# A change to a kernel

A Trainium2 kernel in raw Bass. Each change is traced through the code before it is run; then its result is given, and at the end why.

## The inputs

The reference program's inputs, by name, type and shape:

~~~text
x: float32 [16, 128, 256]
ctx_1024: float32 [16, 128, 256]
g_xattn: float32 [1]
g_ffn: float32 [1]
L0_xattn_ln_g: float32 [256]
L0_xattn_ln_b: float32 [256]
L0_xattn_cln_g: float32 [256]
L0_xattn_cln_b: float32 [256]
L0_xattn_Wq: float32 [256, 1024]
L0_xattn_Wkv: float32 [256, 128]
L0_xattn_Wo: float32 [1024, 256]
L0_xattn_Wff1: float32 [256, 2048]
L0_xattn_Wff2: float32 [1024, 256]
L0_ffn_gate_w: float32 [8, 256]
L0_ffn_up_w: float32 [8, 256, 256]
L0_ffn_up_b: float32 [8, 256]
L0_ffn_down_w: float32 [8, 256, 256]
L0_ffn_down_b: float32 [8, 256]
L0_ffn_sh_up_w: float32 [256, 256]
L0_ffn_sh_up_b: float32 [256]
L0_ffn_sh_down_w: float32 [256, 256]
L0_ffn_sh_down_b: float32 [256]
~~~

## The kernel

This version passes the check below. Parts that the changes do not touch are left out, as marked.

~~~python
from contextlib import ExitStack
import numpy as np
import concourse.bass as bass
from concourse import mybir
F32 = mybir.dt.float32
F32R = mybir.dt.float32r
I32 = mybir.dt.int32
ALU = mybir.AluOpType
ACT = mybir.ActivationFunctionType
AX = mybir.AxisListType
P = 128
NB, D = 16, 256
H, DH = 16, 64
FF = 1024
NE, HID = 8, 256
KT = D // P
NG = NB // 2
GT = 2 * P
NU = 8
# ... lines 20 to 31 left out
def mix_index(name, g, first, last):
    if g is None:
        return MIX_PRO.index(name)
    if first:
        return len(MIX_PRO) + MIX_FIRST.index(name)
    base = len(MIX_PRO) + len(MIX_FIRST) - len(MIX_MID)
    return g * len(MIX_MID) + (base + (MIX_LAST if last else MIX_MID).index(name))
def ln_base(call):
    return call * LN_STEPS
def mix_bank(name, g, first, last):
    if g is None or first:
# ... lines 43 to 51 stand in the diff
PARK_FROM = 2
PARK_STEPS = (2, 4, 5, 7)
STEPS = 4
ST = 4 * P
TPS = ST // P
# ... lines 57 to 76 left out
def program(nc, x, ctx_in, g_xattn, g_ffn, ln_g, ln_b, cln_g, cln_b, Wq, Wkv, Wo, Wff1, Wff2,
            gate_w, up_w, up_b, down_w, down_b, sh_up_w, sh_up_b, sh_down_w, sh_down_b, out):
    stack = ExitStack()
    with stack:
        def sb(name, shape, dt=F32):
            return stack.enter_context(nc.sbuf_tensor(name, shape, dt))
        def sem(name):
            return stack.enter_context(nc.semaphore(name))
# ... lines 85 to 87 left out
        wkv = [sb("wkv_h", [P, KT, P], F32R), sb("wkv_l", [P, KT, P], F32R)]
# ... lines 89 to 94 left out
        gw_t = gate_t[:, 0:4 * NE].rearrange("p (a k e) -> p a k e", a=2, k=KT)
        gw = [[gate_t[:, (KT * a + k) * NE:(KT * a + k) * NE + P] for k in range(KT)] for a in range(2)]
        ones, before = gate_t[:, 4 * NE:4 * NE + P], gate_t[:, 4 * NE + P:4 * NE + 2 * P]
        chosen = gate_t[:, 4 * NE + 2 * P:4 * NE + 2 * P + 3 * NE]
        stage = sb("stage", [P, 2, 1024])
        ident = sb("ident", [P, P])
        NROW = 5 + NE
        cols = sb("cols", [P, KT, NROW])
# ... lines 103 to 111 left out
        cnT, xnT, uT = [[acts[:, 512 * i:512 * (i + 1)].rearrange("p (k n) -> p k n", k=2) for i in (n, n + 1)]
# ... lines 113 to 126 left out
        th = sb("th", [P, GT])
        kvT = th
        u1 = sb("u1", [P, GT])
        uf = sb("uf", [P, GT])
# ... lines 131 to 137 left out
        spare = sb("spare", [P, 4 * ROW + 8])
# ... lines 139 to 208 left out
        hh = q_t.rearrange("p a m n -> p (a m n)").rearrange("p (s a m n) -> p s a m n", s=2, a=2, m=KT)
        hf = norm_probs.rearrange("p s (m n) -> p s m n", m=KT)
# ... lines 211 to 214 left out
        bank = [stack.enter_context(nc.psum_tensor(f"bank{i}", [P, 512], F32)) for i in range(8)]
        sc_ps, t_ps, pv_ps, out_ps, mix_ps = bank[0:2], bank[2], bank[3], bank[4], bank[5:8]
# ... lines 217 to 226 left out
        kv_hi_done = sem("kv_hi_done")
        chunk_hi_done = sem("chunk_hi_done")
        chunk_split_done = [sem(f"chunk_split_done{n}") for n in range(NCA)]
        ring_hi_done = sem("ring_hi_done")
        ring_ready = sem("ring_ready")
# ... lines 232 to 240 left out
        gw_done = sem("gw_done")
        gates_done = sem("gates_done")
        mix_filled = sem("mix_filled")
        mix_freed = sem("mix_freed")
# ... lines 245 to 249 left out
        cnT_ready = sem("cnT_ready")
# ... lines 251 to 267 left out
        tanh_done = sem("tanh_done")
        u1_done = sem("u1_done")
        uh_done = sem("uh_done")
        u_ready = sem("u_ready")
        ff2_done = sem("ff2_done")
# ... lines 273 to 297 left out
        gathered = [sem(f"gathered{i}") for i in range(4)]
        gT_filled = sem("gT_filled")
# ... lines 300 to 309 left out
        y_added = [sem(f"y_added{i}") for i in range(4)]
        up_filled = sem("up_filled")
# ... lines 312 to 318 stand in the diff
        written = sem("written")
        stored = sem("stored")
        block = stack.enter_context(nc.Block())
        def buffer(n):
            if n < NCA:
                i = n % NSTAGE
                return (stage[:, i, :] if i < 2 else spare[:, 0:1024] if i == 2 else slow_stage), i
# ... lines 326 to 332 left out
        def runs(t):
            return 0 <= t < TILES
# ... lines 335 to 347 left out
        def chunk_loads(n):
            s, _ = buffer(n)
            if n >= NCA:
                c = n - NCA
                s = s.rearrange("p (m k n) -> p m k n", m=2, k=KT)
                pair = (sh_up_w, sh_down_w) if c == 0 else (up_w[c - 1], down_w[c - 1])
# ... lines 354 to 360 left out
            if name.startswith("ff1"):
                src = Wff1.rearrange("(k p) (h n) -> p k h n", p=P, h=2)[:, :, :, 256 * i:256 * i + 256]
                dst = s.rearrange("p (k h n) -> p k h n", k=KT, h=2)
                return [(dst[:, k], src[:, k]) for k in range(KT)]
            w = Wff2 if name.startswith("ff2") else Wo
            return [(s.rearrange("p (k n) -> p k n", k=4), w.rearrange("(k p) n -> p k n", p=P)[:, 4 * i:4 * i + 4, :])]
        def stage_value(n):
            parks = 32 * (NG - 2) if n >= NCA and buffer(n)[1] == 0 else 0
# ... lines 369 to 376 stand in the diff
            return rows[2 + TPS * j:2 + TPS * j + TPS].rearrange("b p d -> p b d")
        def halves(bank_ap, two):
            return bank_ap[:, :].rearrange("p (a n) -> p a n", a=two)
        @block.sync
        def _(sp):
            def load_x(g):
                sp.dma_start(xs[:, 2 * g:2 * g + 2, :], x[2 * g:2 * g + 2].rearrange("b p d -> p b d")
                             ).then_inc(x_in[g], 16)
            def load_ctx(g):
                if g > 0:
                    sp.wait_ge(cnorm_done, g)
                sp.dma_start(ct[:, :, :], ctx_in[2 * g:2 * g + 2].rearrange("b p d -> p b d")
                             ).then_inc(ctx_loaded, 16)
            def load_chunk(n):
                buf = buffer(n)[1]
                before = [m for m in range(n) if buffer(m)[1] == buf]
                if before:
                    split(sp, before[-1])
                for dst, src in chunk_loads(n):
# ... lines 396 to 406 stand in the diff
            load_ctx(2)
            load_chunk(NCA)
            split(sp, 8)
            split(sp, 9)
            for g in range(1, NG - 1):
                if g > 1:
                    sp.wait_ge(park_stored, 32 * (g - 1))
# ... lines 414 to 419 left out
                sp.wait_ge(park_lo, 4 * g)
                for i, part in enumerate(park_parts):
                    sp.dma_start(parked[e - PARK_FROM, :, i::2, :],
                                 part.bitcast(F32).rearrange("p (m k) n -> p m (k n)", m=2)).then_inc(park_stored, 16)
            sp.wait_ge(park_stored, 32 * (NG - 2))
            for c in (1, 2):
                load_chunk(NCA + c)
            sp.wait_ge(pad_done, 3)
            sp.wait_ge(starts_done, 1)
# ... lines 429 to 445 left out
            sp.wait_ge(wo_done, NG * NU)
            sp.wait_ge(bias_stored, 16)
            sp.wait_ge(down_sums_stored, 16)
# ... lines 449 to 454 left out
            def load_tile(t):
                unit = units.pop(t)
                sp.dma_start(rows_g[:, t % 4, :], by_tile[bass.ds(unit, 1)].rearrange("a p n -> p (a n)")
                             ).then_inc(gathered[t % 4], 16)
            by_tile = slot_rows.rearrange("(a p) n -> a p n", p=P)
            sp.wait_ge(dn_freed, USE_DOWN[0] + 2)
            sp.dma_start(tiles_of(out, 0), xs[:, 0:TPS, :]).then_inc(written, 16)
            sp.wait_ge(tables_done, 1)
            units = {t: tile_unit(t) for t in range(4)}
            sp.wait_ge(routed, 64 * (NG + 1))
            for t in range(TILES):
                if t >= 4:
                    units[t] = tile_unit(t)
                    sp.wait_ge(meta_ready, t - 3)
                load_tile(t)
            sp.wait_ge(written, 16)
        @block.gpsimd
        def _(pool):
            pool.memset(ident[:, :], 0.0).then_inc(ident_done, 1)
# ... lines 474 to 484 left out
            pool.iota(token_step, [[0, 2]], base=GT, channel_multiplier=0)
            pool.memset(before.bitcast(F32), 1.0).then_inc(sort_consts, 1)
            pool.wait_ge(sort_consts, 1)
            pool.affine_select(out=before, in_=before.bitcast(F32), compare_op=ALU.is_gt, fill=0.0,
# ... lines 489 to 499 stand in the diff
                                   ).then_inc(ready, 1)
            def expert_lo(c):
                src, dst = expert_split(c)
                pool.wait_ge(ring_hi_done, c + 1)
                for m in range(2):
                    for k in range(KT):
                        done = pool.tensor_tensor(dst[:, 2 * m + 1, k], src[:, m, k], dst[:, 2 * m, k].bitcast(F32),
                                                  ALU.subtract)
                done.then_inc(ring_ready, 1)
# ... lines 509 to 511 left out
            def iteration(g, first=False, last=False):
                for s in range(NU):
                    u = g * NU + s
                    pool.wait_ge(rden_done, u + 1)
                    pool.tensor_tensor(pr[:, s % 2], pr[:, s % 2],
                                       rden[:, s % 2, :].unsqueeze(2).broadcast_to((P, 4, P)),
                                       ALU.mult).then_inc(probs_ready, 1)
# ... lines 519 to 524 stand in the diff
                        pool.wait_ge(token_done, g + 1)
# ... lines 526 to 528 left out
                    if s == 5 and not first:
                        pool.wait_ge(routed, g * 64)
                        pool.tensor_tensor(tokens, tokens, token_step.unsqueeze(2).broadcast_to((P, 2, NE)), ALU.add
# ... lines 532 to 534 left out
                    if s in PARK_STEPS and not first and not last:
                        k = PARK_STEPS.index(s)
                        pool.wait_ge(park_hi, g * 4 + (k - 3))
                        pool.tensor_tensor(park_parts[1][:, k], park_src[:, k], park_parts[0][:, k].bitcast(F32),
                                           ALU.subtract).then_inc(park_lo, 1)
# ... lines 540 to 559 left out
                    if s == 4 and last:
                        pool.wait_ge(pad_done, 3)
                        for i in range(4):
                            r = slice(32 * i, 32 * i + 32)
# ... lines 564 to 570 stand in the diff
                    transposed_lo(xnT, g * 2 + 4, xnT_ready)
# ... lines 572 to 575 left out
            split_lo(2)
# ... lines 577 to 583 stand in the diff
            iteration(NG - 1, last=True)
# ... lines 585 to 593 left out
                send(xrow_last, k)
# ... lines 595 to 605 stand in the diff
            pool.wait_ge(stored, 16 * (TPS - 1))
            for t in range(TILES):
# ... lines 608 to 623 left out
                pool.indirect_dma_start(out_rows, bass.IndirectOffsetOnAxis(ap=meta[:, t, 0:1].bitcast(I32), axis=0),
                                        ys[:, at:at + D], None, compute_op=ALU.add).then_inc(y_added[t % 4], 16)
# ... lines 626 to 628 left out
        def _(act):
# ... lines 630 to 638 left out
            def keys_hi(g, first, last):
# ... lines 640 to 643 left out
                act.activation(kvT[:, :], b[:, 0:GT], ACT.Copy).then_inc(kvT_done, 1)
# ... lines 645 to 648 left out
            def values_hi(g, first, last):
                b = mix_ps[mix_bank("V", g, first, last)]
                act.wait_ge(mix_filled, mix_index("V", g, first, last) + 1)
                if g is not None:
                    act.wait_ge(pv_filled, g * NU + NU)
                act.activation(vv[0][:, :, DH:2 * DH], turned_values(b), ACT.Copy).then_inc(vh_done, 1)
            def queries_hi(pair, g, first, last):
                b = mix_ps[mix_bank(f"QP{pair}", g, first, last)]
                act.wait_ge(mix_filled, mix_index(f"QP{pair}", g, first, last) + 1)
                act.activation(q[0][:, 2 * pair:2 * pair + 2, :], halves(b, 2), ACT.Copy).then_inc(qh_done, 1)
            def attended_hi(u, very_first):
# ... lines 660 to 662 left out
                act.activation(oT[0][:, :, :], attended, ACT.Copy).then_inc(oh_done, 1)
            def probs_hi(u, very_first):
                act.wait_ge(pT_filled, u + 1)
# ... lines 666 to 679 stand in the diff
                        attended_hi(u - 2, first and s == 2)
                    if s < NU:
# ... lines 682 to 686 left out
                        for h in range(4):
# ... lines 688 to 706 stand in the diff
                        act.activation(park_parts[0][:, k], park_src[:, k], ACT.Copy).then_inc(park_hi, 1)
# ... lines 708 to 711 left out
                    if s == 5 and not first:
                        act.wait_ge(x1norm_done, g)
                        act.wait_ge(routed, g * 64)
                        act.activation(xrow[:, :, 0:D], xn[:, 0:2, :], ACT.Copy).then_inc(row_copied, 1)
# ... lines 716 to 719 left out
                    if s == 4 and not first:
                        act.wait_ge(mix_filled, mix_index("X1T", g, first, last) + 1)
# ... lines 722 to 731 left out
            def x1_hi(g, b):
                act.activation(xmT[0][:, :, bass.ds(g * GT, GT)], halves(b, KT), ACT.Copy).then_inc(xmh_done, 1)
# ... lines 734 to 736 left out
            def expert_hi(c):
                src, dst = expert_split(c)
                landed(act, NCA + c)
                act.activation(dst[:, 0::2], src, ACT.Copy).then_inc(ring_hi_done, 1)
            def split_hi(n):
                src, hi, _ = chunk_split(n)
                landed(act, n)
                act.activation(hi, src, ACT.Copy).then_inc(chunk_hi_done, 1)
            split_hi(1)
            split_hi(2)
            act.wait_ge(gates_loaded, 32)
# ... lines 748 to 760 stand in the diff
                iteration(g)
            iteration(NG - 1, last=True)
            def hidden_hi(step):
                def activate(m):
                    act.wait_ge(up_filled, step * KT + m + 1)
                    if step >= 2:
                        act.wait_ge(h_ready, (step - 2) * KT + m + 1)
                    act.activation(hf[:, step % 2, m, :], up_ps[2 * (step % 2) + m][:, :], ACT.Silu, bias=cols[:, m, 4:5]
                                   ).then_inc(silu_done, 1)
                def high_part(m):
                    act.wait_ge(silu_done, step * KT + m + 1)
                    if m == 0 and step >= 2:
                        act.wait_ge(dn_filled, USE_DOWN[step - 2] + 1)
                    act.activation(hh[:, step % 2, 0, m, :], hf[:, step % 2, m, :], ACT.Copy).then_inc(hh_done, 1)
# ... lines 775 to 790 left out
            def tile_step(t, c):
# ... lines 792 to 798 left out
                if runs(t - 3):
# ... lines 800 to 803 left out
                    act.activation(ys[:, (n % RING) * D:(n % RING) * D + D], y_biased[(c + 1) % 2], ACT.Copy,
                                   scale=meta[:, n, 1:2]).then_inc(y_copied, 1)
# ... lines 806 to 810 left out
        def _(dve):
# ... lines 812 to 875 left out
            def keys_lo(g, first, last, gn):
# ... lines 877 to 886 left out
                done.then_inc(mix_freed, 1)
                if g is not None and not first:
                    dve.wait_ge(mix_freed, mix_index("K", g, first, last) + 1)
            def values_lo(g, first, last, gn):
                b = mix_ps[mix_bank("V", g, first, last)]
                dve.wait_ge(vh_done, gn + 1)
                dve.tensor_tensor(vv[1][:, :, DH:2 * DH], turned_values(b), vv[0][:, :, DH:2 * DH].bitcast(F32),
                                  ALU.subtract).then_inc(mix_freed, 1)
            def queries_lo(pair, g, first, last, gn):
                b = mix_ps[mix_bank(f"QP{pair}", g, first, last)]
# ... lines 897 to 906 stand in the diff
            dve.wait_ge(zeros_done, 1)
# ... lines 908 to 913 left out
            dve.wait_ge(cols_filled, 1)
# ... lines 915 to 945 stand in the diff
                                  ).then_inc(o_ready, 1)
            def x1_lo(g, b):
                at = bass.ds(g * GT, GT)
                dve.wait_ge(xmh_done, g + 1)
                return dve.tensor_tensor(xmT[1][:, :, at], halves(b, KT), xmT[0][:, :, at].bitcast(F32), ALU.subtract)
            def iteration(g, first=False, last=False):
                call = g + 1
                lo, hi = 4 if last else 0, 4 if first else 6
                at_step = 0
                def small_steps(count):
                    nonlocal at_step
                    for at_step in range(at_step, at_step + count):
# ... lines 958 to 963 stand in the diff
                        dve.wait_ge(scores_filled, u + 1)
                        if not (first and s < 2):
# ... lines 966 to 971 stand in the diff
                        if not last:
                            dve.wait_ge(ctx_loaded, g * 16 + 32)
                        small_steps(2)
# ... lines 975 to 995 left out
                    if s == 6 and not first:
                        take_logits(g - 1, mix_ps[mix_bank("GL", g, first, last)]).then_inc(mix_freed, 1)
                        dve.wait_ge(mix_freed, mix_index("GL", g, first, last) + 1)
# ... lines 999 to 1005 left out
                    if s < NU:
                        dve.wait_ge(exp_done, u + 1)
# ... lines 1008 to 1013 stand in the diff
                        dve.wait_ge(pTh_done, u)
                        dve.tensor_tensor(pT[1][:, :], t_ps[:, :], pT[0][:, :].bitcast(F32), ALU.subtract
                                          ).then_inc(pT_ready, 1)
                    if s == 5 and not first:
                        dve.wait_ge(mix_filled, mix_index("GL", g, first, last) + 1)
# ... lines 1019 to 1038 stand in the diff
                        choose(g - 1)
                        choice_total(g - 1)
# ... lines 1041 to 1092 left out
            def hot_choices(n):
                dve.wait_ge(route_step, n * ROUTE_STEPS + 3)
                dve.tensor_tensor(hot, top_e.unsqueeze(3).broadcast_to((P, 2, 2, NE)),
                                  iota_e.unsqueeze(1).unsqueeze(1).broadcast_to((P, 2, 2, NE)), ALU.is_equal
                                  ).then_inc(route_step, 1)
# ... lines 1098 to 1161 left out
            def hidden_lo(step, ms=(0, 1)):
                for m in ms:
                    dve.wait_ge(hh_done, step * KT + m + 1)
                    dve.tensor_tensor(hh[:, step % 2, 1, m, :], hf[:, step % 2, m, :], hh[:, step % 2, 0, m, :].bitcast(F32),
                                      ALU.subtract).then_inc(h_ready, 1)
            def add_shared(j, pairs_of=(0, 1)):
                for pair in pairs_of:
                    use = USE_DOWN[j] + pair
                    at = xs[:, TPS * j + 2 * pair:TPS * j + 2 * pair + 2, :]
                    dve.wait_ge(dn_filled, use)
                    dve.wait_ge(dn_freed, use)
                    dve.scalar_tensor_tensor(at, halves(dn_ps[use % 4], 2), gates[:, 1:2], at, ALU.mult, ALU.add
                                             ).then_inc(dn_freed, 1)
# ... lines 1175 to 1238 left out
            token_ranks(gl[:, GT + 2 * NE:]).then_inc(dn_freed, 1)
# ... lines 1240 to 1244 left out
            add_shared(0)
            hidden_lo(2)
            dve.wait_ge(pad_done, 3)
# ... lines 1248 to 1257 stand in the diff
                nonlocal experts_of
                w, k = divmod(max(t - 2, 0), WINDOW)
                k += min(t - 2, 0)
# ... lines 1261 to 1266 stand in the diff
                    dve.wait_ge(bias_in, 32)
                if runs(t):
                    e = dve.snap((experts_of >> (SHIFT * (k + 2))) & (NE - 1))
                    dve.wait_ge(tile_up_filled, t + 1)
                    dve.tensor_tensor(biased[c % 2][:, :], bank[2 + c % 2][:, 0:HID], up_bias[:, bass.ds(e * HID, HID)],
                                      ALU.add).then_inc(tile_biased, 1)
                if runs(t + 2):
                    dve.wait_ge(xgh_done, t + 3)
                    dve.tensor_tensor(xg[1][:, c % 2], halves(bank[c % 2], 4)[:, 0:2, :], xg[0][:, c % 2].bitcast(F32),
                                      ALU.subtract).then_inc(xg_ready, 1)
                if runs(t - 1):
                    dve.wait_ge(hTh_done, t)
                    dve.tensor_tensor(hsT[1][(c + 1) % 2][:, :, :], halves(bank[4 + (c + 1) % 2], 4)[:, 0:2, :],
                                      hsT[0][(c + 1) % 2][:, :, :].bitcast(F32), ALU.subtract).then_inc(hT_ready, 1)
                if t == -1:
# ... lines 1282 to 1290 stand in the diff
                    dve.wait_ge(tile_down_filled, t - 1)
                    if t > TILES:
                        dve.wait_ge(y_copied, t - 3)
                    dve.tensor_tensor(y_biased[c % 2], bank[6 + c % 2][:, 0:D], down_bias[:, bass.ds(e * D, D)],
                                      ALU.add).then_inc(down_biased, 1)
            tile_loop(tile_step)
        @block.tensor
        def _(pe):
# ... lines 1299 to 1302 left out
            def mix(name, g, first, last):
                n = mix_index(name, g, first, last)
                if not (isinstance(n, int) and n < 3):
                    pe.wait_ge(mix_freed, n - 2)
# ... lines 1307 to 1313 left out
            def norm_T(name, g, first, last, gn):
# ... lines 1315 to 1317 left out
                transposes(b, xn[:, 0:2] if isx else xn[:, 2:4]).then_inc(mix_filled, 1)
            def keys(g, first, last, gn):
                b = mix("K", g, first, last)
                if g is not None and not first:
                    count_choices(b[:, GT:], g - 1).then_inc(ranks_filled, 1)
                pe.wait_ge(cnT_ready, gn + 1)
                for k in range(KT):
                    done = matmul3(b[:, 0:GT], [w[:, k, :] for w in wkv], [t[:, k, :] for t in cnT], k == 0, k == KT - 1)
                done.then_inc(mix_filled, 1)
            def values(g, first, last, gn):
# ... lines 1328 to 1330 left out
                    done = pe.transpose(b[:, i * P:(i + 1) * P], kvT[:, i * P:(i + 1) * P], ident[:, :])
                done.then_inc(mix_filled, 1)
# ... lines 1333 to 1338 stand in the diff
                        done = matmul3(b[:, i * GT:(i + 1) * GT], [w[:, k, m * P:(m + 1) * P] for w in wq],
                                       [t[:, k, :] for t in xnT], k == 0, k == KT - 1)
                done.then_inc(mix_filled, 1)
            def logits(b, g):
                for k in range(KT):
                    done = matmul3(b[:, 0:GT], [w[k] for w in gw],
# ... lines 1345 to 1369 left out
            def project(u, s, last_of_group):
# ... lines 1371 to 1377 left out
                for m in range(2):
                    done = pe.matmul(at, oT[1][:, m, :], wo[0][:, 2 * (s // 2) + m, :], start=False,
# ... lines 1380 to 1388 stand in the diff
                        pe.wait_ge(exp_done, u - 1)
                    if s in (0, 2):
                        n = (mix_index("KV"[s // 2], None, False, False) if first
                             else mix_index(f"QP{s // 2}", g - 1, False, False))
                        pe.wait_ge(mix_freed, n + 1)
                    if s in (4, 6):
                        pe.wait_ge(mix_freed, mix_index(f"QP{s // 2}", g, first, last) + 1)
# ... lines 1396 to 1413 left out
                for s in range(NU + 2):
# ... lines 1415 to 1427 left out
                    if s == 4 and not first:
                        b = mix("X1T", g, first, last)
                        pe.wait_ge(x1norm_done, g)
                        transposes(b, xn[:, 0:2]).then_inc(mix_filled, 1)
                    if s == 5 and not first:
                        gl = mix("GL", g, first, last)
                        pe.wait_ge(gw_done, 2)
                        pe.wait_ge(mix_freed, mix_index("X1T", g, first, last) + 1)
                        logits(gl, g - 1).then_inc(mix_filled, 1)
# ... lines 1437 to 1442 left out
                    if s == NU and last:
                        count_choices(mix("RK", g, first, last)[:, GT:], g - 1).then_inc(ranks_filled, 1)
                    if s == NU:
                        attend(u - 2, s, False)
                    if 1 <= s <= NU:
                        pe.wait_ge(probs_ready, u)
                        if not (first and s == 1):
                            pe.wait_ge(pT_ready, u - 1)
                        for h in range(4):
# ... lines 1452 to 1458 stand in the diff
                        for b in range(2):
                            for n, w in enumerate(wf2):
                                pe.matmul(out_ps[:, b * D:(b + 1) * D], uT[0][:, (s - 1) % 2, b * P:(b + 1) * P],
                                          w[:, s - 1, :], start=s == 1 and b == 0 and n == 0, stop=False,
                                          skip_group_check=True)
                        pe.wait_ge(u_ready, u)
# ... lines 1465 to 1467 left out
                        done.then_inc(ff2_done, 1)
# ... lines 1469 to 1486 left out
            for k in range(KT):
                done = pe.transpose(bank[0][:, k * NROW:(k + 1) * NROW], rows[:, k * P:(k + 1) * P],
                                    ident[0:NROW, 0:NROW])
# ... lines 1490 to 1492 left out
            keep_busy(12)
# ... lines 1494 to 1501 stand in the diff
            keys(None, False, False, 0)
# ... lines 1503 to 1511 left out
            def shared_up(j, parts=((0, 0), (0, 1), (1, 0), (1, 1))):
                for m, k in parts:
# ... lines 1514 to 1516 left out
                                   [t[:, k, j * ST:(j + 1) * ST] for t in xmT], k == 0, k == KT - 1)
# ... lines 1518 to 1527 stand in the diff
                    for k in range(KT):
                        done = matmul3(b, [hh[:, j % 2, a, k, t * P:(t + 1) * P] for a in range(2)],
                                       [shared[:, 2 + a, k, 0:D] for a in range(2)], k == 0, k == KT - 1)
                    if t % 2 == 1:
                        done.then_inc(dn_filled, 1)
# ... lines 1533 to 1544 left out
            pe.wait_ge(mix_freed, len(MIX_PRO) + len(MIX_FIRST) + (NG - 2) * len(MIX_MID) + len(MIX_LAST))
# ... lines 1546 to 1551 left out
            shared_down(0, (0,))
            pe.wait_ge(lgt_done, NG)
            turn_logits(gl, lgT_last)
            shared_down(0, (1, 2))
            count_choices(gl[:, GT + 2 * NE:], NG - 1).then_inc(ranks_filled, 1)
            shared_down(0, (3,))
# ... lines 1558 to 1566 stand in the diff
                k += min(t - 2, 0)
                if t == -2:
                    pe.wait_ge(silu_done, KT * (TPS - 1))
                if t == 0:
                    pe.wait_ge(silu_done, KT * TPS)
                    pe.wait_ge(ring_ready, NPOS)
# ... lines 1573 to 1625 left out
~~~

## The check

Each version is built for the chip and then run in the instruction-level simulator with its race detector on. The run must end, and the outputs must be finite and agree with the reference within bounds. A version can fail by a data race, a semaphore race, a deadlock, NaN or inf, wrong values, a read of memory that it has not written, or a refusal by the build. The simulator fills memory that was never written with NaN and refuses most reads of bytes that still belong to an earlier tile.

## Change 1, to the kernel above

~~~diff
--- before.py
+++ after.py
@@ -43,9 +43,10 @@
         return mix_index(name, g, first, last) % 3
     return (len(MIX_PRO) + len(MIX_FIRST) + (MIX_LAST if last else MIX_MID).index(name)) % 3
 CHUNKS_A = ["wkv", "wq0", "wq1", "ff1_0", "ff2_0", "wo_0", "ff1_1", "ff1_2", "ff2_1", "wo_1", "ff1_3"]
-EARLY = 6
 CHUNK_SLOT = {0: [6], 1: [7], 2: [8], 3: [9], 4: [10]}
-LO_ON_POOL = (2, 4, 5, 6, 7, 8, 9, 10)
+LO_ON_POOL = (2, 4, 5, 7, 8, 9, 10)
+HI_ORDER = (1, 2, 3, 4, 6, 5, 7, 8, 9, 10)
+LO_PARTS = {1: 2, 2: 2, 4: 4}
 NSTAGE = 4
 NCA = len(CHUNKS_A)
 NPOS = 3
@@ -312,7 +313,6 @@
         silu_done = sem("silu_done")
         hh_done = sem("hh_done")
         h_ready = sem("h_ready")
-        last_h_ready = sem("last_h_ready")
         dn_filled = sem("dn_filled")
         gl_filled = sem("gl_filled")
         dn_freed = sem("dn_freed")
@@ -369,8 +369,11 @@
             return 16 * sum(len(chunk_loads(m)) for m in range(n + 1) if buffer(m)[1] == buffer(n)[1]) + parks
         def landed(eng, n):
             eng.wait_ge(stage_full[buffer(n)[1]], stage_value(n))
-        def split(eng, n):
-            eng.wait_ge(chunk_split_done[n] if n < NCA else ring_ready, 1 if n < NCA else n - NCA + 1)
+        def split(eng, n, part=None):
+            if n >= NCA:
+                eng.wait_ge(ring_ready, n - NCA + 1)
+            else:
+                eng.wait_ge(chunk_split_done[n], LO_PARTS.get(n, 1) if part is None else part)
         def turned_values(b):
             return b[:, 0:2 * P].rearrange("p (i n) -> p i n", i=2)[:, :, DH:P]
         def tiles_of(rows, j):
@@ -396,11 +399,14 @@
                     sp.dma_start(dst, src).then_inc(stage_full[buf], 16)
             load_ctx(0)
             load_x(0)
-            for n in range(NCA):
+            for n in range(5):
                 load_chunk(n)
-                if n == EARLY - 1:
-                    load_ctx(1)
-                    load_x(1)
+            load_chunk(6)
+            load_ctx(1)
+            load_x(1)
+            load_chunk(5)
+            for n in range(7, NCA):
+                load_chunk(n)
             for g in range(2, NG):
                 load_x(g)
             sp.dma_start(bias_copy[0], up_b).then_inc(bias_stored, 16)
@@ -489,11 +495,12 @@
                                base=0, pattern=[[1, P]], channel_multiplier=-1).then_inc(sort_consts, 1)
             def split_lo(n):
                 src, hi, lo = chunk_split(n)
-                pool.wait_ge(chunk_hi_done, n)
+                pool.wait_ge(chunk_hi_done, HI_ORDER.index(n) + 1)
                 for i in range(4):
                     src_i, hi_i, lo_i = [t[:, i] if len(t.shape) == 3 else t[:, 256 * i:256 * i + 256] for t in (src, hi, lo)]
                     done = pool.tensor_tensor(lo_i, src_i, hi_i.bitcast(F32), ALU.subtract)
-                done.then_inc(chunk_split_done[n], 1)
+                    if (i + 1) % (4 // LO_PARTS.get(n, 1)) == 0:
+                        done.then_inc(chunk_split_done[n], 1)
             def transposed_lo(dst, count, ready):
                 pool.wait_ge(tfh_done, count)
                 pool.tensor_tensor(dst[1][:, :, :], tf[:, :, :], dst[0][:, :, :].bitcast(F32), ALU.subtract
@@ -519,6 +526,8 @@
                     pool.wait_ge(uh_done, u + 1)
                     pool.tensor_tensor(uT[1][:, s % 2, :], uf[:, :], uT[0][:, s % 2, :].bitcast(F32),
                                        ALU.subtract).then_inc(u_ready, 1)
+                    if first and s == 0:
+                        split_lo(5)
                     if s == 0 and not first:
                         pool.wait_ge(slots_done, g)
                         pool.wait_ge(row_copied, g)
@@ -564,7 +573,7 @@
                             pool.dma_start(out[0, r, :], pad_row[r, 0:D]).then_inc(y_added[i], 16)
                     if s in (4, 5) and last:
                         expert_lo(s - 4)
-                    if first:
+                    if first and s > 0:
                         for n in CHUNK_SLOT.get(s, []):
                             split_lo(n)
                 if not last:
@@ -577,7 +586,6 @@
             pool.wait_ge(down_sums_done, 1)
             pool.dma_start(bias_copy[1], down_rows).then_inc(down_sums_stored, 16)
             split_lo(4)
-            split_lo(5)
             iteration(0, first=True)
             with pool.Fori(1, NG - 1) as g:
                 iteration(g)
@@ -595,11 +603,6 @@
             def store_tiles(j):
                 pool.wait_ge(dn_freed, USE_DOWN[j] + 2)
                 pool.dma_start(tiles_of(out, j), xs[:, TPS * j:TPS * j + TPS, :]).then_inc(stored, 16)
-            for m in range(KT):
-                step = TPS - 1
-                pool.wait_ge(hh_done, step * KT + m + 1)
-                pool.tensor_tensor(hh[:, step % 2, 1, m, :], hf[:, step % 2, m, :], hh[:, step % 2, 0, m, :].bitcast(F32),
-                                   ALU.subtract).then_inc(last_h_ready, 1)
             for j in range(1, TPS):
                 store_tiles(j)
             pool.wait_ge(written, 16)
@@ -666,14 +669,26 @@
                 if not very_first:
                     act.wait_ge(pv_filled, u)
                 act.activation(pT[0][:, :], t_ps[:, :], ACT.Copy).then_inc(pTh_done, 1)
+            def hidden_high(s, g, first, last):
+                u = g * NU + s
+                act.wait_ge(mix_freed, mix_index(f"FF{s}", g, first, last) + 1)
+                if not (first and s < 2):
+                    act.wait_ge(ff2_done, u - 1)
+                act.activation(uT[0][:, s % 2, :], uf[:, :], ACT.Copy).then_inc(uh_done, 1)
+            def hidden_tanh(s, g, first, last):
+                u = g * NU + s
+                b = mix_ps[mix_bank(f"FF{s}", g, first, last)]
+                act.wait_ge(mix_filled, mix_index(f"FF{s}", g, first, last) + 1)
+                if not (first and s == 0):
+                    act.wait_ge(u1_done, u)
+                act.activation(th[:, :], b[:, GT:2 * GT], ACT.Tanh, scale=0.5).then_inc(tanh_done, 1)
             def iteration(g, first=False, last=False):
                 for s in range(NU + 2):
                     u = g * NU + s
-                    if 1 <= s <= NU:
-                        act.wait_ge(mix_freed, mix_index(f"FF{s - 1}", g, first, last) + 1)
-                        if not (first and s < 3):
-                            act.wait_ge(ff2_done, u - 2)
-                        act.activation(uT[0][:, (s - 1) % 2, :], uf[:, :], ACT.Copy).then_inc(uh_done, 1)
+                    if 1 <= s <= NU and not (first and s == 1):
+                        hidden_high(s - 1, g, first, last)
+                    if first and s == 0:
+                        hidden_tanh(s, g, first, last)
                     if s == NU + 1 and last:
                         expert_hi(2)
                     if s >= 2:
@@ -688,19 +703,17 @@
                             done = act.activation(pr[:, s % 2, h, :], sc_ps[s % 2][:, h * P:(h + 1) * P], ACT.Exp,
                                                   bias=nmax[:, s % 2, h:h + 1], accum_out=den[:, s % 2, h:h + 1])
                         done.then_inc(exp_done, 1)
+                    if first and s == 0:
+                        hidden_high(s, g, first, last)
                     if first:
-                        for n in CHUNK_SLOT.get(s, []):
+                        for n in [5] if s == 0 else CHUNK_SLOT.get(s, []):
                             split_hi(n)
                     if s == NU and not last:
                         transposed_hi("TXx", g, first, last, xnT[0])
                     if 1 <= s <= NU:
                         probs_hi(u - 1, first and s == 1)
-                    if s < NU:
-                        b = mix_ps[mix_bank(f"FF{s}", g, first, last)]
-                        act.wait_ge(mix_filled, mix_index(f"FF{s}", g, first, last) + 1)
-                        if not (first and s == 0):
-                            act.wait_ge(u1_done, u)
-                        act.activation(th[:, :], b[:, GT:2 * GT], ACT.Tanh, scale=0.5).then_inc(tanh_done, 1)
+                    if s < NU and not (first and s == 0):
+                        hidden_tanh(s, g, first, last)
                     if s in PARK_STEPS and not first and not last:
                         k = PARK_STEPS.index(s)
                         act.wait_ge(stage_full[0], g * 32 + stage_value(8))
@@ -748,13 +761,16 @@
             act.activation(gates[:, :], gates_in[:, :], ACT.Tanh).then_inc(gates_done, 1)
             transposed_hi("TXx", None, False, False, xnT[0])
             split_hi(3)
+            landed(act, 0)
+            act.activation(wkv[0][:, :, :], stage[:, 0, 0:KT * P].rearrange("p (k n) -> p k n", k=KT), ACT.Copy
+                           ).then_inc(kv_hi_done, 1)
             transposed_hi("TXc", None, False, False, cnT[0])
             queries_hi(0, None, False, False)
             queries_hi(1, None, False, False)
             keys_hi(None, False, False)
             values_hi(None, False, False)
             split_hi(4)
-            split_hi(5)
+            split_hi(6)
             iteration(0, first=True)
             act.sem_inc(row_copied, 1)
             with act.Fori(1, NG - 1) as g:
@@ -897,10 +913,23 @@
                 dve.wait_ge(qh_done, gn * 4 + (pair + 1))
                 dve.tensor_tensor(q[1][:, 2 * pair:2 * pair + 2, :], halves(b, 2),
                                   q[0][:, 2 * pair:2 * pair + 2, :].bitcast(F32), ALU.subtract).then_inc(mix_freed, 1)
-            def early_lo(n):
+            def early_lo(n, part=0):
                 src, hi, lo = chunk_split(n)
-                dve.wait_ge(chunk_hi_done, n)
+                dve.wait_ge(chunk_hi_done, HI_ORDER.index(n) + 1)
+                if n == 1:
+                    src, hi, lo = [t[:, 512 * part:512 * part + 512] for t in (src, hi, lo)]
                 dve.tensor_tensor(lo, src, hi.bitcast(F32), ALU.subtract).then_inc(chunk_split_done[n], 1)
+            def gate_parts():
+                gate_cols = cols[:, :, 5:NROW]
+                dve.tensor_copy(gw_t[:, 0], gate_cols).then_inc(gw_done, 1)
+                dve.wait_ge(gw_done, 1)
+                dve.tensor_tensor(gw_t[:, 1], gate_cols, gw_t[:, 0].bitcast(F32), ALU.subtract).then_inc(gw_done, 1)
+            def key_weights():
+                landed(dve, 0)
+                kv = stage[:, 0, 0:KT * P].rearrange("p (k n) -> p k n", k=KT)
+                dve.wait_ge(kv_hi_done, 1)
+                dve.tensor_tensor(wkv[1][:, :, :], kv, wkv[0][:, :, :].bitcast(F32), ALU.subtract
+                                  ).then_inc(chunk_split_done[0], 1)
             for t in (*kz, *vv):
                 last = dve.memset(t[:].bitcast(F32), 0.0)
             last.then_inc(zeros_done, 1)
@@ -915,31 +944,23 @@
             dve.tensor_copy(cols[:, :, :], bank[0][:, 0:KT * NROW].rearrange("p (k n) -> p k n", k=KT)
                             ).then_inc(cols_done, 1)
             dve.wait_ge(cols_done, 1)
-            landed(dve, 0)
-            kv = stage[:, 0, 0:KT * P].rearrange("p (k n) -> p k n", k=KT)
-            dve.tensor_copy(wkv[0][:, :, :], kv).then_inc(kv_hi_done, 1)
-            dve.wait_ge(kv_hi_done, 1)
-            dve.tensor_tensor(wkv[1][:, :, :], kv, wkv[0][:, :, :].bitcast(F32), ALU.subtract
-                              ).then_inc(chunk_split_done[0], 1)
             def first_lo(dst, count, ready):
                 dve.wait_ge(tfh_done, count)
                 dve.tensor_tensor(dst[1], tf[:, :, :], dst[0].bitcast(F32), ALU.subtract).then_inc(ready, 1)
             transposed("TXx", None, False, False, 0)
-            early_lo(1)
+            early_lo(1, 0)
             first_lo(xnT, 1, xnT_ready)
             transposed("TXc", None, False, False, 0)
-            gate_cols = cols[:, :, 5:NROW]
-            dve.tensor_copy(gw_t[:, 0], gate_cols).then_inc(gw_done, 1)
-            dve.wait_ge(gw_done, 1)
-            dve.tensor_tensor(gw_t[:, 1], gate_cols, gw_t[:, 0].bitcast(F32), ALU.subtract).then_inc(gw_done, 1)
+            key_weights()
+            first_lo(cnT, 2, cnT_ready)
             dve.wait_ge(down_rows_in, 32)
             dve.tensor_tensor(down_rows, down_rows, shared_rows, ALU.add).then_inc(down_sums_done, 1)
-            first_lo(cnT, 2, cnT_ready)
             queries_lo(0, None, False, False, 0)
             early_lo(3)
             queries_lo(1, None, False, False, 0)
             keys_lo(None, False, False, 0)
             values_lo(None, False, False, 0)
+            early_lo(1, 1)
             def attended_lo(u):
                 dve.wait_ge(oh_done, u + 1)
                 dve.tensor_tensor(oT[1][:, :, :], attended, oT[0][:, :, :].bitcast(F32), ALU.subtract
@@ -958,6 +979,21 @@
                         norm_step(call, at_step, lo, hi, None if last else g + 1, None if last else g + 1,
                                   None if first else g - 1, (xnorm_done, g + 1))
                     at_step += 1
+                def hidden_values(s):
+                    u = g * NU + s
+                    b = mix_ps[mix_bank(f"FF{s}", g, first, last)]
+                    dve.wait_ge(tanh_done, u + 1)
+                    dve.scalar_tensor_tensor(u1[:, :], th[:, :], 1.0, b[:, GT:2 * GT], ALU.add, ALU.mult
+                                             ).then_inc(u1_done, 1)
+                    if s in (1, 2, 3):
+                        small_steps(1)
+                    if s == 6 and not first:
+                        hot_choices(g - 1)
+                    dve.wait_ge(u1_done, u + 1)
+                    if not (first and s == 0):
+                        dve.wait_ge(u_ready, u)
+                    dve.scalar_tensor_tensor(uf[:, :], b[:, 0:GT], 0.5, u1[:, :], ALU.mult, ALU.mult
+                                             ).then_inc(mix_freed, 1)
                 for s in range(NU + 2):
                     u = g * NU + s
                     if s < NU:
@@ -966,6 +1002,8 @@
                             dve.wait_ge(exp_done, u - 1)
                         dve.tensor_reduce(nmax[:, s % 2, :], halves(sc_ps[s % 2], 4), AX.X, ALU.max, negate=True
                                           ).then_inc(nmax_done, 1)
+                    if first and s == 0:
+                        hidden_values(s)
                     if s == 0 and not first:
                         residual(g - 1)
                         dve.wait_ge(x1_done, g)
@@ -1008,6 +1046,9 @@
                         if not (first and s < 2):
                             dve.wait_ge(probs_ready, u - 1)
                         dve.reciprocal(rden[:, s % 2, :], den[:, s % 2, :]).then_inc(rden_done, 1)
+                    if first and s == 0:
+                        early_lo(6)
+                        gate_parts()
                     if s == 6 and not first:
                         best_experts(g - 1)
                     if 1 <= s <= NU:
@@ -1019,20 +1060,8 @@
                         dve.tensor_copy(lgT, mix_ps[mix_bank("GL", g, first, last)][0:NE, 0:GT]).then_inc(lgt_done, 1)
                     if s == 6 and not first:
                         expert_numbers(g - 1)
-                    if s < NU:
-                        b = mix_ps[mix_bank(f"FF{s}", g, first, last)]
-                        dve.wait_ge(tanh_done, u + 1)
-                        dve.scalar_tensor_tensor(u1[:, :], th[:, :], 1.0, b[:, GT:2 * GT], ALU.add, ALU.mult
-                                                 ).then_inc(u1_done, 1)
-                        if s in (1, 2, 3):
-                            small_steps(1)
-                        if s == 6 and not first:
-                            hot_choices(g - 1)
-                        dve.wait_ge(u1_done, u + 1)
-                        if not (first and s == 0):
-                            dve.wait_ge(u_ready, u)
-                        dve.scalar_tensor_tensor(uf[:, :], b[:, 0:GT], 0.5, u1[:, :], ALU.mult, ALU.mult
-                                                 ).then_inc(mix_freed, 1)
+                    if s < NU and not (first and s == 0):
+                        hidden_values(s)
                     if s == 4 and not first:
                         x1_lo(g - 1, mix_ps[mix_bank("X1T", g, first, last)]).then_inc(mix_freed, 1)
                     if s == 6 and not first:
@@ -1248,10 +1277,11 @@
             dve.wait_ge(pads_stored, 16 * (NE + 1 + NPAD))
             tables()
             add_shared(1)
+            hidden_lo(TPS - 1)
             window_table()
+            add_shared(2)
             dve.wait_ge(tables_done, 2)
             experts_of = dve.value_load(window[0:1, 0:1])
-            add_shared(2)
             add_shared(3, (0,))
             turn_margins()
             def tile_step(t, c):
@@ -1261,6 +1291,9 @@
                 def pick_meta(n, at):
                     e = dve.snap((experts_of >> (SHIFT * at)) & (NE - 1))
                     dve.tensor_copy(meta[:, n, :], rows_g[:, n % 4, bass.ds(e * 2 + D, 2)]).then_inc(meta_ready, 1)
+                if t in (-2, -1):
+                    dve.wait_ge(gathered[t + 2], 16)
+                    pick_meta(t + 2, t + 2)
                 if t > 2 and k == 0:
                     experts_of = dve.value_load(window[w:w + 1, 0:1])
                 if t == 0:
@@ -1282,9 +1315,7 @@
                     add_shared(3, (1,))
                 if t == 1:
                     turn_table()
-                    for n in range(3):
-                        pick_meta(n, n)
-                if t >= 1 and runs(t + 2):
+                if t >= 0 and runs(t + 2):
                     pick_meta(t + 2, k + 4)
                 if runs(t - 2):
                     e = dve.snap((experts_of >> (SHIFT * k)) & (NE - 1))
@@ -1333,6 +1364,9 @@
             def queries(pair, g, first, last, gn):
                 b = mix(f"QP{pair}", g, first, last)
                 pe.wait_ge(xnT_ready, gn + 1)
+                if first and pair == 2:
+                    split(pe, 1)
+                    split(pe, 2)
                 for i in range(2):
                     m = 2 * pair + i
                     for k in range(KT):
@@ -1380,9 +1414,9 @@
                                      stop=last_of_group and m == 1, skip_group_check=True)
                 done.then_inc(wo_done, 1)
             def iteration(g, first=False, last=False):
-                def chunk(n):
+                def chunk(n, part=None):
                     if first:
-                        split(pe, n)
+                        split(pe, n, part)
                 def scores(s):
                     u = g * NU + s
                     if not (first and s < 2):
@@ -1452,7 +1486,7 @@
                             done = pe.transpose(t_ps[:, h * P:(h + 1) * P], pr[:, (s - 1) % 2, h, :], ident[:, :])
                         done.then_inc(pT_filled, 1)
                     if 1 <= s <= NU:
-                        chunk([4, 8][(s - 1) // 4])
+                        chunk([4, 8][(s - 1) // 4], s if s < 5 else None)
                         if s == 1 and not first:
                             pe.wait_ge(x1_done, g)
                         pe.wait_ge(uh_done, u)
@@ -1494,8 +1528,8 @@
             norm_T("TXx", None, False, False, 0)
             norm_T("TXc", None, False, False, 0)
             keep_busy(20)
-            split(pe, 1)
-            split(pe, 2)
+            split(pe, 1, 1)
+            split(pe, 2, 1)
             queries(0, None, False, False, 0)
             queries(1, None, False, False, 0)
             split(pe, 0)
@@ -1518,10 +1552,7 @@
                     if k == KT - 1:
                         done.then_inc(up_filled, 1)
             def shared_down(j, tiles=range(TPS)):
-                if j < TPS - 1:
-                    pe.wait_ge(h_ready, KT * j + KT)
-                else:
-                    pe.wait_ge(last_h_ready, KT)
+                pe.wait_ge(h_ready, KT * j + KT)
                 for t in tiles:
                     use = USE_DOWN[j] + t // 2
                     b = (down_bank(use) if t % 2 == 0 else dn_ps[use % 4])[:, t % 2 * D:t % 2 * D + D]
@@ -1558,9 +1589,9 @@
             shared_up(3)
             shared_down(1)
             shared_down(2)
+            shared_down(3)
             pe.wait_ge(tables_done, 2)
             experts_of = pe.value_load(window[0:1, 0:1])
-            shared_down(3)
             def tile_step(t, c):
                 nonlocal experts_of
                 w, k = divmod(max(t - 2, 0), WINDOW)
~~~

### Trace

1. The diff, in order.
 - Constants: `EARLY` goes, chunk 6 leaves `LO_ON_POOL`, and `HI_ORDER` and `LO_PARTS` are new.
 - `last_h_ready` is removed. `split` gains a part count on `chunk_split_done`.
 - SP loads chunks 0 to 4, then 6, ctx/x 1, 5, and 7 to 10.
 - Pool: `split_lo` counts parts, and `split_lo(5)` moves into iteration 0, slot 0. The step-3 low part of `hh` is removed.
 - Act: `hidden_high` and `hidden_tanh` are factored out and run early at first/s=0. Act now writes `wkv[0]`, and `split_hi(6)` precedes `split_hi(5)`.
 - DVE: `early_lo` has parts, `gate_parts` and `key_weights` move, and `hidden_values` runs early at first/s=0. It takes over `hidden_lo(TPS - 1)`, moves `add_shared(2)`, and picks meta 0 and 1 at t=-2 and -1.
 - PE: partial waits on chunks 1, 2 and 4. `shared_down(3)` waits `h_ready` and precedes the `tables_done` wait.

2. High-part order. Act issues 1, 2, 3, 4, 6, then 5 at s=0, then 7 to 10 from slots 1 to 4. `HI_ORDER.index(n) + 1` gives 1, 2, 3, 4, 5 (chunk 6), 6 (chunk 5), 7 to 10. Each wait names its own increment.

3. Stage buffers are n % 4. Chunk 6 follows 2 in buffer 2, and chunk 5 follows 1 in buffer 1. The loads within each buffer stay ascending, so `stage_value` still counts correctly. `load_chunk(6)` waits `chunk_split_done[2]` ≥ 2 and `load_chunk(5)` waits `chunk_split_done[1]` ≥ 2. Could the latter hang? Its second increment is `early_lo(1, 1)`, after `values_lo` in the DVE prologue. That prologue needs chunks 0 to 3, which SP has already issued. No cycle appears.

4. Part counts. For n=2, `(i + 1) % 2 == 0` fires at i=1 and 3. For n=4 it fires four times, and for any other n that Pool splits once, at i=3. Prologue queries use m = 0 to 3, columns 0 to 511, which are part 1. `queries` with `first and pair == 2` waits for everything before columns 512 and up. FF2 at s=1 reads `w[:, 0, :]` after part 1 of chunk 4, at s=4 `w[:, 3, :]` after part 4, and at s=5 it uses chunk 8 with count 1. The layout inside `chunk_split` is left out, but the printed uses agree with it.

5. Key weights. Act copies `wkv[0]` after `landed(act, 0)` and increments `kv_hi_done`. DVE waits for it, writes `wkv[1]`, and increments `chunk_split_done[0]`. PE keys and the reload of buffer 0 both wait on that. Act's copy needs only the DMA, so DVE waiting in `key_weights` before `first_lo(cnT, 2, ...)` is not circular. `gate_parts` writes `gw_t` in iteration 0, and the printed logits wait `gw_done` ≥ 2.

6. First slot. DVE does nmax 0 and waits `tanh_done` 1. Act's tanh needs only FF0 filled. DVE then frees FF0, and act does exp and `hidden_high(0)`. For s=0 and 1 no `ff2_done` wait is needed, and afterwards `u - 1` equals the old `u - 2` of the following slot. `uf` is rewritten only after `u_ready`. Pool waits `uh_done` 1, then `split_lo(5)` waits count 6, which act supplies after `hidden_high(0)`. `th` aliases `kvT`, but act passed `mix_filled` for V before its tanh, which follows PE's reads. Any `mix_freed` increment inside lines 975 to 995 is left out.

7. Last hidden step. `hidden_lo(3)` waits `hh_done` 7 and 8 and raises `h_ready` to 8, and `shared_down(3)` waits 2*3+2 = 8. Act's `high_part(0)` for step 3 needs `shared_down(1)` filled, and DVE's preceding `add_shared(1)` already waited on that. `window_table` follows `hidden_lo(3)`, so PE reaching `tables_done` later makes no cycle.

8. Meta indices. At t=-2, n=0, at=0. At t=-1, n=1, at=1. At t=0, k = -2, so n=2 and at = 2. At t=1, k = -1 and at = 3. At t=2, at = 4. The indices are right. `dve.wait_ge(gathered[t + 2], 16)` covers the new early reads of `rows_g[:, 0]` and `rows_g[:, 1]`. For n=2 the wait `xgh_done` 3 at t=0 stands before the pick.

9. What else does `meta_ready` release? SP runs `sp.wait_ge(meta_ready, t - 3)` and then `load_tile(t)`, writing `rows_g[:, t % 4, :]`. At t=4 the wait is 1 and the target slot is 0. At t=5 the wait is 2 and the slot is 1. Slot 0 also holds tile 0's token rows, which PE transposes into `bank[0]` on the way to `xg` (those PE lines are left out; act's copy is counted by `xgh_done`).
 - Before the change, `meta_ready` 1 came at DVE t=1, after `xgh_done` reached 4 in that same step. The transposes of tiles 0 to 3 were therefore finished, and SP could overwrite slot 0.
 - After it, the t=-2 pick sits above `dve.wait_ge(xgh_done, t + 3)`. `meta_ready` 1 then follows only DVE's own read and `gathered[0]` 16.

10. Does anything earlier on DVE cover PE's read of tile 0? The preceding `add_shared(3, (0,))` proves only the first pair of `shared_down(3)`. PE then has the second pair, the `tables_done` wait, `value_load`, and `silu_done` before tile 0. `turn_margins` is left out, but its name points to routing work, not to tile rows. SP's `tile_unit(4)` is left out too; it yields an index. No printed line orders PE's reads of `rows_g[:, 0]` before the DMA of tile 4.
 - Tile 1 is alike. The pick at t=-1 follows `xgh_done` 1 from t=-2, which proves tile 0 only. `meta_ready` 2 then releases tile 5 into slot 1.
 - In the middle, at t=6, the pick for n=8 follows `xgh_done` 9, so slot 0 is free when tile 12 waits 9. The steady state is safe.

11. The Trainium skill's DMA page says that a full completion increment shows that data has landed and that the issuing engine's waits are the ordering available. SP's wait does not carry PE's read of the slot here. PE's own wait on `gathered[0]` also becomes unordered with tile 4's increment, a semaphore fault of the same origin. The overwriting DMA's data precede its increment, so the memory conflict is met first.

12. Weighing: chunk reordering, part counts, the early slot and the moved last low part all close on printed lines. The early meta pick releases `rows_g` slots 0 and 1 while PE's reads are unordered with the refill. The forecast is a data race between the gather DMA of tile 4 (or 5) and PE's read of tile 0 (or 1), with left-out waits in `tile_unit` or `turn_margins` the remaining doubt.

Verdict before the run: it fails with a data race (chance of passing: 24 in 100).

### Result

The version failed with a data race.

~~~text
RaceCondition: Single-core race (core 0)
WRITE(spare) without proper synchronization with prior op READ(spare) which is PE instruction #3403, but this WRITE is only synchronized with PE instructions through #3390. The current op is SDMA packets on HWDGE queue of SP (qSPDynamicHW) engines 0,1,2,3,4,5,6,7,8,9,10,11,12,13,14,15 (#91 on engine 0).
Prior Instruction I-8495 :  PE Matmult wait:S[gathered0]>=16 out=[dt.float32@bank0_set:[[512, 128], [1, 128]]] in=[dt.float32@ident_set:[[128, 128], [1, 128]], dt.float32@spare_set:[[1096, 128], [1, 128]]] start_tensor_calc=True stop_tensor_calc=True is_transpose=True tile_size=(128, 128) tile_position=(0, 0) 
Current Instruction I-354 :  SP DMACopy out=[dt.float32@spare_set:[[1096, 128], [1, 272]], R64[SP_bcreg0_lo:SP_bcreg0_hi]] in=[dt.float32@slot_rows_set:R[SP_tmp_352][[272, 128], [1, 272]], R64[SP_bcreg0_lo:SP_bcreg0_hi]] queue=qSPDynamicHW mode=Copy oob_is_err=True cce_op=AluOpType.bypass single_packet=False ant_dge_precooked=True  update:S[gathered0]+=16
~~~

## Trying a fix

Steps 9 and 10 found it: PE #3403 is a tile 0 transpose reading slot 0 of `rows_g` in `spare`; SP's copy of 272 columns, likely tile 4, is ordered only after PE #3390. The early picks must follow `xgh_done`, for slot 1 too.

~~~diff
--- before.py
+++ after.py
@@ -1292,7 +1292,4 @@
                     e = dve.snap((experts_of >> (SHIFT * at)) & (NE - 1))
                     dve.tensor_copy(meta[:, n, :], rows_g[:, n % 4, bass.ds(e * 2 + D, 2)]).then_inc(meta_ready, 1)
-                if t in (-2, -1):
-                    dve.wait_ge(gathered[t + 2], 16)
-                    pick_meta(t + 2, t + 2)
                 if t > 2 and k == 0:
                     experts_of = dve.value_load(window[w:w + 1, 0:1])
@@ -1316,5 +1313,5 @@
                 if t == 1:
                     turn_table()
-                if t >= 0 and runs(t + 2):
+                if runs(t + 2):
                     pick_meta(t + 2, k + 4)
                 if runs(t - 2):
~~~

At t=-2 and -1, `k + 4` is 0 and 1, so the indices stay. Each pick now follows `xgh_done` t+3, which covers the gather and PE's reads of that tile, before `meta_ready` releases the slot. Counts are unchanged, and SP needs nothing new, so no cycle appears. The picks still precede `turn_table`; a left-out alias of `meta`, or another fault that the race hid, is the remaining risk. Chance of passing: 82 in 100.

The patched version passed the check.

The run confirms that the version passes with the picks of tiles 0 and 1 after their `xgh_done` waits; the patched version was not run on a chip. It cures the fault. Steps t=-2 and -1 keep their picks, which give up only their place at the head of the step. The slot 1 part was not tested alone. That `xgh_done` covers PE's reads of a tile rests on Act and PE lines that are left out. An SP wait on `xgh_done` before `load_tile(t)` is another place to mend.

## Why change 1 failed

The refill of a buffer slot must be ordered after the reads of every engine that reads the slot. SP's refill waits on `meta_ready`, which DVE raises by its own read, while PE also reads the slot. Before the change the picks of tiles 0, 1 and 2 stood at DVE t=1, below that step's `xgh_done` wait, and this wait protected PE's reads.

A chip could be harmed: by the Trainium skill's DMA page the ordering available is a semaphore wait by the issuing engine, and SP's did not carry PE's read of the slot. No run on a chip shows wrong data.

The trace in hindsight. Step 9 decided it, by asking what `meta_ready` releases besides DVE's own read; step 10 extended it to tile 5 in slot 1, which was not reported. Steps 9 and 10 hold. The doubt kept in step 12 about `turn_margins` and `tile_unit` is settled: neither ordered the reported pair. Step 11 is false in its second fault, PE's `gathered[0]` wait against tile 4's increment. At t=-2 DVE waits for `gathered[0]` 16 before it raises `meta_ready` 1, and SP issues tile 4 only after that. Tile 4's increment is therefore ordered after the increments that PE's wait counts, and this makes it safe for that wait even where it is not ordered after the wait itself. Steps 4 and 6 also rest partly on left-out lines.

To carry over. When a read is moved earlier and its increment also frees a buffer slot, check that every other engine reading the slot is still ordered before the refill, especially in the first trips, where the pick stands above the wait that used to cover them.
